# A change to a kernel

A Trainium2 kernel in raw Bass. Each change is traced through the code before it is run; then its result is given, and at the end why.

## The inputs

From the reference program:

~~~python
kernel_name = 'mk_seq_postln_d1_jaxref_r4_b59cee'
_drawn_inputs = setup_inputs
def setup_inputs(seed: int=0):
    np.random.seed(seed)
    _w = jnp.asarray
    def _L0_attn_setup():
        import jax, jax.numpy as jnp
        import numpy as np
        IN_FEATURES = 512
        HEAD_NUM = 64
        D = IN_FEATURES // HEAD_NUM
        SCALE = float(np.sqrt(D))
        key = jax.random.key(seed)
        ks = jax.random.split(key, 9)
        F = IN_FEATURES
        x = jax.random.normal(ks[0], (4, 256, F), dtype=jnp.float32)
        w = lambda k: jax.random.normal(k, (F, F), dtype=jnp.float32) * 0.02
        b = lambda k: jax.random.normal(k, (F,), dtype=jnp.float32) * 0.01
        return {'x': x, 'Wq': w(ks[1]), 'bq': b(ks[2]), 'Wk': w(ks[3]), 'bk': b(ks[4]), 'Wv': w(ks[5]), 'bv': b(ks[6]), 'Wo': w(ks[7]), 'bo': b(ks[8])}
    _L0_attn_in = _L0_attn_setup()
    def _L0_ffn_setup():
        import jax, jax.numpy as jnp
        import numpy as np
        TOPK = 6
        CAP = 256
        ROUTE_SCALE = 1.0
        key = jax.random.key(seed)
        k = jax.random.split(key, 6)
        B, T, C = (2, 512, 512)
        E, H, HS = (64, 64, 128)
        std = 0.01
        return {'x': jax.random.normal(k[0], (B, T, C), jnp.float32), 'w_gate': jax.random.normal(k[1], (C, E), jnp.float32) * std, 'w_shared_up': jax.random.normal(k[2], (C, 2 * HS), jnp.float32) * std, 'w_shared_down': jax.random.normal(k[3], (HS, C), jnp.float32) * std, 'w_up': jax.random.normal(k[4], (E, C, 2 * H), jnp.float32) * std, 'w_down': jax.random.normal(k[5], (E, H, C), jnp.float32) * std}
    _L0_ffn_in = _L0_ffn_setup()
    _d = {'L0_attn_x': _L0_attn_in['x'], 'L0_attn_Wq': _L0_attn_in['Wq'], 'L0_attn_bq': _L0_attn_in['bq'], 'L0_attn_Wk': _L0_attn_in['Wk'], 'L0_attn_bk': _L0_attn_in['bk'], 'L0_attn_Wv': _L0_attn_in['Wv'], 'L0_attn_bv': _L0_attn_in['bv'], 'L0_attn_Wo': _L0_attn_in['Wo'], 'L0_attn_bo': _L0_attn_in['bo'], 'L0_ffn_w_gate': _L0_ffn_in['w_gate'], 'L0_ffn_w_shared_up': _L0_ffn_in['w_shared_up'], 'L0_ffn_w_shared_down': _L0_ffn_in['w_shared_down'], 'L0_ffn_w_up': _L0_ffn_in['w_up'], 'L0_ffn_w_down': _L0_ffn_in['w_down']}
    _x0 = _d['L0_attn_x']
    _d['L0_attn_x'] = jax.random.normal(jax.random.fold_in(jax.random.key(seed), 1), (1, 2048, 512), dtype=_x0.dtype)
    del _x0
    return _d
def setup_inputs(seed=0):
    import zlib
    import numpy as np
    out = dict(_drawn_inputs(seed))
    spreads = {}
    factors = {'L0_attn_Wq': 8.0,
     'L0_attn_bq': 8.0,
     'L0_attn_Wk': 8.0,
     'L0_attn_bk': 8.0,
     'L0_attn_Wv': 7.693,
     'L0_attn_bv': 8.0,
     'L0_attn_Wo': 6.288,
     'L0_attn_bo': 5.907,
     'L0_ffn_w_gate': 8.0,
     'L0_ffn_w_shared_up': 8.0,
     'L0_ffn_w_shared_down': 8.0,
     'L0_ffn_w_up': 8.0,
     'L0_ffn_w_down': 8.0}
    for name, (base, spread) in spreads.items():
        noise = np.random.default_rng([zlib.crc32(name.encode()), seed]).standard_normal(out[name].shape)
        drawn = base * np.exp(spread * noise) if base else spread * noise
        out[name] = jnp.asarray(drawn.astype(out[name].dtype))
    for name, factor in factors.items():
        out[name] = (out[name] * factor).astype(out[name].dtype)
    return out
~~~

## The kernel

This version passes the check below. Parts that the changes do not touch are left out, as marked.

~~~python
from contextlib import ExitStack
import numpy as np
import concourse.bass as bass
from concourse import mybir
F32 = mybir.dt.float32
F32R = mybir.dt.float32r
BF16 = mybir.dt.bfloat16
U32 = mybir.dt.uint32
ALU = mybir.AluOpType
ACT = mybir.ActivationFunctionType
AX = mybir.AxisListType
P = 128
BANK = 512
# ... lines 14 to 24 left out
def build(nc, x, x_t, Wq, bq, Wk, bk, Wv, bv, Wo, bo, w_gate, w_sup, w_sdown, w_up, w_down, out):
    _, T, C = x.shape
    D = 64
    H = C // D
    SCALE = float(np.sqrt(8.0))
    E = w_gate.shape[2]
    HE = w_down.shape[1]
    HS = w_sdown.shape[0]
    KC = C // P
    TOPK, CAP, EPS = 6, 256, 1e-5
# ... lines 35 to 37 left out
    NCH = T // QC
# ... lines 39 to 44 left out
    ctx = ExitStack()
    with ctx:
        def sb(name, shape, dt=F32, stack=ctx):
            return stack.enter_context(nc.sbuf_tensor(name, shape, dt))
        def sem(name):
            return ctx.enter_context(nc.semaphore(name))
        def hbm(name, shape, dt=F32):
            return nc.dram_tensor(name, shape, dt).ap()
        q_hbm = hbm("q_hbm", (H // 2, 2, P, T))
        x1_hbm = hbm("x1_hbm", (T, C))
        disp_hbm = hbm("disp_hbm", (E * CAP, WITH))
# ... lines 56 to 58 left out
        pv_acc = ctx.enter_context(nc.psum_tensor("pv_acc", [P, BANK], F32))
        misc = ctx.enter_context(nc.psum_tensor("misc", [P, BANK], F32))
# ... lines 61 to 65 left out
        code_of = sb("code_of", [P, E], U32)
        att = ExitStack()
        rows_first = ExitStack()
# ... lines 69 to 71 left out
        rows_first.close()
        k_stack = sb("k_stack", [P, H, T], F32R, att)
        early = ExitStack()
        w_raw = [None] + [sb(f"w_raw{i}", [P, KC, C], F32, early) for i in (1, 2)]
        raw_k = ExitStack()
        w_raw[0] = sb("w_raw0", [P, KC, C], F32, raw_k)
        raw_k.close()
        q_hi = [sb("q_hi0", [P, 2 * BANK], F32R, early)]
        q_lo = [sb("q_lo0", [P, 2 * BANK], F32R, early)]
        q_hi.append(sb("q_hi1", [P, 2 * BANK], F32R, early))
        q_lo.append(sb("q_lo1", [P, 2 * BANK], F32R, early))
        x_lo = sb("x_lo", [P, NT, KC, P], F32R, early)
        early.close()
        v_pair = sb("v_pair", [P, NT, H, P], F32R, att)
        wo_sb = sb("wo_sb", [P, KC, C], F32, att)
        wg_sb = sb("wg_sb", [P, KC, E], F32, att)
        bo_all = sb("bo_all", [P, C], F32, att)
        before = sb("before", [P, P], BF16, att)
        ones_bf = sb("ones_bf", [P, P], BF16, att)
        iota_e = sb("iota_e", [P, E], F32, att)
        count_so_far = sb("count_so_far", [P, E], BF16, att)
# ... lines 93 to 95 left out
        pro = ExitStack()
# ... lines 97 to 99 left out
        v_rows = ExitStack()
        v_gap = sb("v_gap", [P, 2, C], F32, v_rows)
        v_plain = [sb(f"v_plain{i}", [P, 2, C], F32, v_rows) for i in range(2)]
        v_rows.close()
# ... lines 104 to 106 left out
        pro.close()
# ... lines 108 to 119 left out
        class Routing:
            def __init__(self, name):
# ... lines 122 to 125 left out
                self.score = sb(f"score{name}", [P, E], F32, att)
                self.top = sb(f"top{name}", [P, 8], F32, att)
                self.top_i = sb(f"top_i{name}", [P, 8], U32, att)
                self.picked = sb(f"picked{name}", [P, E], BF16, att)
            def over_turned(self, x1_t):
                self.x1_t = x1_t
                self.onehot = x1_t[:, 0:TOPK * E // P, :].rearrange("p a b -> p (a b)").rearrange(
                    "p (k e) -> p k e", e=E)
# ... lines 134 to 136 left out
        att.close()
        NB, NY, NU = 8, 4, 4
        late = ExitStack()
        rows_all = sb("rows_all", [P, NB, 2, WITH])
        rows = [rows_all[:, i, :, :] for i in range(NB)]
        sup_w = sb("sup_w", [P, KC, 2 * HS])
# ... lines 143 to 148 stand in the diff
        up_pairs.append(sb(f"up_pair{NB // 2 - 1}", [P, 2, KC, 2 * HE]))
        rows_hi = [sb(f"rows_hi{i}", [P, KC, CAP], F32R) for i in range(2)]
        rows_lo = [sb(f"rows_lo{i}", [P, KC, CAP], F32R) for i in range(2)]
        gate_e = [sb(f"gate_e{i}", [P, CAP]) for i in range(2)]
        gate_g = [sb(f"gate_g{i}", [P, CAP]) for i in range(2)]
        hid = [sb(f"hid{i}", [P, CAP]) for i in range(2)]
        base = sb("base", [P, NT, C])
        moe = ExitStack()
        down_w = [sb(f"down_w{i}", [2 * HE, C], F32, moe) for i in range(NB // 2)]
        y_out = [sb(f"y_out{i}", [P, 2, C], F32, moe) for i in range(NY)]
        up_hi = [sb(f"up_hi{i}", [P, KC, 2 * HE], F32R, moe) for i in range(NU)]
        up_lo = [sb(f"up_lo{i}", [P, KC, 2 * HE], F32R, moe) for i in range(NU)]
        row_at = sb("row_at", [P, 2 * E], U32, moe)
        hit = [sb(f"hit{i}", [P, 2, 2, TOPK], U32, moe) for i in range(2)]
        NP, ND = 13, 6
        rows_hi.append(sb("rows_hi2", [P, KC, CAP], F32R, moe))
        rows_lo.append(sb("rows_lo2", [P, KC, CAP], F32R, moe))
        up_pairs += [sb(f"up_pair{i}", [P, 2, KC, 2 * HE], F32, moe) for i in range(NB // 2, NP - 2)]
# ... lines 167 to 172 stand in the diff
        f_mv = hid[0][:, 12:12 + 2 * NT].rearrange("p (t n) -> p t n", n=2)
        f_rstd, f_shift = (hid[0][:, 44 + i * NT:44 + (i + 1) * NT] for i in range(2))
        g_const, g_lo, g_vlo, g_join, g_bias, g_root, g_count = (sem(f"pool_{n}") for n in (
# ... lines 176 to 180 left out
        p_flip, p_up, p_down = (sem(f"pe_{n}") for n in ("rows_turned", "up", "down"))
# ... lines 182 to 184 left out
        a_suphi, a_rhi, a_uphi, a_gate, a_y = (sem(f"act_{n}") for n in ("sup_hi", "rows_hi", "up_hi", "gate", "y"))
# ... lines 186 to 190 left out
        v_suplo, v_rlo, v_gate, v_hid, v_base, v_y = (sem(f"dve_{n}") for n in (
            "sup_lo", "rows_lo", "gate", "hid", "base", "y"))
# ... lines 193 to 196 left out
        d_bias, d_bv, d_once, d_wo, d_zero, d_sup = (sem(f"dma_{n}") for n in (
            "bias", "bv", "once", "wo", "zero", "sup"))
        d_qst, d_q = [sem(f"dma_q_store{i}") for i in range(2)], [sem(f"dma_q{i}") for i in range(2)]
# ... lines 200 to 206 stand in the diff
        d_down = [sem(f"dma_down{b}") for b in range(ND)]
        d_yzero, d_fill = sem("dma_y_zero"), sem("dma_zero_block")
# ... lines 209 to 214 left out
        NS = NT // 2
        V_LATE = 2
# ... lines 217 to 231 stand in the diff
        for s in range(LAST + LAG):
            takes += ([("turn", s - LAG)] if s >= LAG else []) + ([("scores", s)] if s < LAST else [])
            takes += [("v", NS - V_LATE + s)] if s < V_LATE else []
        for n in range(-LEAD, NI + 1):
# ... lines 236 to 239 left out
        for kind in ("flip", "up", "down"):
            takes += [(kind, NI + d) for d in range(DEFER)]
# ... lines 242 to 244 left out
        def wait_bank(e, take, bank):
# ... lines 246 to 256 left out
            elif kind == "turn" and bank == 0:
# ... lines 258 to 262 left out
            elif kind == "flip":
                e.wait_ge(v_rlo, n + 1)
            elif kind == "up":
                e.wait_ge(v_hid, n + 1)
            elif n < SH or n >= NI:
                e.wait_ge(v_base, n + 1 if n < SH else n - E + 1)
# ... lines 269 to 280 left out
        def y_made(e, g, t):
            if t or g % 2:
                e.wait_ge(a_y, g + 1)
            else:
# ... lines 285 to 294 stand in the diff
            if n >= SH + NY:
                e.wait_ge(d_y[n % NY], 32 * ((n - SH) // NY))
        def y_pair(n):
            return n + 1 if n == NI - 2 else SH + 2 * ((n - SH) // 2) + 2
        def x_piece(i):
            return (0, slice(i, i + 1)) if i < KC else (i - KC + 1, slice(0, KC))
        def w_piece(i):
            return (0, slice(i, i + 1)) if i < KC else (i - KC + 1, slice(0, KC))
# ... lines 303 to 311 left out
        AHEAD, K_ROUTE, END = NB - 1, 16, NCH - 1
# ... lines 313 to 343 left out
        def bank_of(c, j):
            return pv_acc if c == END and j else misc
        def after(n, part):
            return 3 * (n + LEAD) + part
        def split_at(n):
            g = n if n < NU else n + NU - SH if n >= SH else -1
            return range(g, g + 1) if 0 <= g < E else range(0)
        def group_of(n):
            return n if n < SH - 1 else NS - 1 if n == SH - 1 else n - NI + SH - 1
        def rows_of_item(n):
            return group_of(n) if n < SH else n - NI if n >= NI else (n - SH) % NB
        def rows_in(e, n):
            b = rows_of_item(n)
            g = E + b if n >= NI else n - SH if n >= SH else -NB
# ... lines 358 to 367 left out
        def load_rows(e, n):
            b = rows_of_item(n)
            if n >= NI:
                rows_free(e, b, E + b)
# ... lines 372 to 410 left out
        def load_down(e, pair):
# ... lines 412 to 416 left out
            else:
                e.wait_ge(p_down, y_pair(SH + 2 * (pair - ND)))
# ... lines 419 to 437 left out
        def sync(e):
# ... lines 439 to 465 left out
            for n in range(8):
                pair, g = divmod(n, 2)
                e.wait_ge(v_qlo, n + 1)
                for part, src in ((0, q_hi[g]), (1, q_lo[g])):
                    e.dma_start(q_hbm[pair, part, :, g * 2 * BANK:(g + 1) * 2 * BANK],
# ... lines 471 to 473 left out
            def load_q(m):
                c, h = divmod(m, H)
# ... lines 476 to 478 left out
                for half in (slice(0, D), slice(D, P)):
# ... lines 480 to 519 left out
            for s in range(LAST + LAG + 2):
# ... lines 521 to 523 left out
                mv, uv = divmod(s - LAG - 1, STEPS)
                if mv >= 0 and uv == STEPS - 1:
                    e.wait_ge(v_scaled, mv + 1)
                    e.dma_start(moved[0:D, :], scaled[D:P, :]).then_inc(d_moved, 16)
                    if mv % H == H - 1 and mv // H < END:
                        jobs.append(chunk_end(mv // H))
                mj, uj = divmod(s - LAG - 2, STEPS)
# ... lines 531 to 541 left out
                elif 2 * STEPS <= s < 2 * STEPS + E - Z_EARLY:
                    zero_disp(range(Z_EARLY + s - 2 * STEPS, Z_EARLY + s - 2 * STEPS + 1))
                elif s % 4 == 0 and E <= s < E + 4 * NZ:
                    e.dma_start(y_pieces[(s - E) // 4], zero_hbm[:, 0:2 * C]).then_inc(d_yzero, 16)
# ... lines 546 to 550 left out
            for pair in range(NB // 2, ND):
# ... lines 552 to 556 left out
            for n in range(SH - 2, NI):
                while loaded < NI and loaded <= n + (AHEAD if loaded < SH + NB else NB + 1):
                    load_rows(e, loaded)
                    loaded += 1
                for pair in range(ups, min(E // 2, (n + 2 * NP - SH + 4) // 2)):
# ... lines 562 to 568 stand in the diff
            e.wait_ge(d_yzero, 16 * NZ)
            for b in range(NY):
                e.wait_ge(d_y[b], 32 * (E // NY))
            for u in range(NT):
# ... lines 573 to 576 left out
                else:
                    for i in range(PIECES):
                        two = slice(2 * i, 2 * i + 2)
# ... lines 580 to 583 left out
        def gpsimd(e):
# ... lines 585 to 591 left out
            e.iota(iota_e[:, :], [[1, E]], base=0, channel_multiplier=0, allow_small_or_imprecise_dtypes=True)
            e.iota(code_row[:, :, :], [[P * TOPK, NT], [1, TOPK]], base=CODE_0, channel_multiplier=TOPK,
                   allow_small_or_imprecise_dtypes=True)
            e.iota(code_of[:, :], [[CODE_E, E]], base=CODE_0, channel_multiplier=0)
# ... lines 596 to 599 left out
            for g in range(NS):
                e.wait_ge(a_vhi, 2 * g + 2)
                src = v_plain[g % 2][:, 0, :].rearrange("p (h c) -> p h c", h=H)
                e.tensor_tensor(v_pair[:, 2 * g, :, D:P], src, v_pair[:, 2 * g, :, 0:D].bitcast(F32),
                                ALU.subtract).then_inc(g_vlo, 1)
# ... lines 605 to 616 left out
            def scatter(c, j, k):
                if k == 0:
                    e.wait_ge(v_code, 2 * c + j + 1)
                e.indirect_dma_start(
                    disp_hbm, bass.IndirectOffsetOnAxis(scat[j][:, k:k + 1], 0), sent_of_chunk(c, j), None,
                    bounds_check=E * CAP - 1, oob_is_err=False).then_inc(d_scat[j], 16)
            def chunk_end(c):
# ... lines 624 to 632 left out
                if c == 0:
                    e.wait_ge(d_zero, 16 * E)
# ... lines 635 to 663 left out
            for s in range(LAST + LAG + 2):
                r = s - LAG
                if 0 <= r < LAST and r % 2:
                    m, u = divmod(r, STEPS)
                    e.wait_ge(a_copy, r // 2 + 1)
                    e.tensor_tensor(p_lo[1][:, 2:4, :], prob[:, m % 2, :, (4 * u + 2) * P:(4 * u + 4) * P],
                                    p_hi[1][:, 2:4, :].bitcast(F32), ALU.subtract).then_inc(g_lo, 1)
                side_step(jobs)
                mv, uv = divmod(s - LAG - 1, STEPS)
                if mv >= 0 and uv == STEPS - 1 and mv % H == H - 1 and mv // H < END:
                    jobs.append(chunk_end(mv // H))
# ... lines 675 to 692 left out
            for n in range(-LEAD, NI + 1):
                for g in split_at(n):
                    if not low_by_dve(g):
# ... lines 696 to 698 left out
                        e.tensor_tensor(up_lo[g % NU][:, :, :], up_w(g),
                                        up_hi[g % NU][:, :, :].bitcast(F32), ALU.subtract).then_inc(g_wlo, 1)
# ... lines 701 to 725 left out
        def scalar(e):
# ... lines 727 to 742 left out
            for n in range(8):
# ... lines 744 to 747 left out
                for odd in range(2):
                    hi = slice(odd * D, (odd + 1) * D)
                    e.activation(k_stack[hi, 2 * pair + odd, g * 2 * BANK:(g + 1) * 2 * BANK],
                                 slot_of_take("k", n)[hi, :], ACT.Identity,
                                 bias=bias_k[hi, pair:pair + 1]).then_inc(a_khi, 1)
# ... lines 753 to 782 left out
            def raise_score(c, j):
                e.wait_ge(p_gate, 2 * c + j + 1)
                e.activation(routing_of(c, j).score[:, :], bank_of(c, j)[:, 0:E], ACT.Exp,
# ... lines 786 to 807 left out
            for s in range(LAST + LAG + 2):
                r = s - LAG
                m, u = divmod(r, STEPS)
                if 0 <= r < LAST:
# ... lines 812 to 815 left out
                    for half in range(2):
                        two = slice(2 * half, 2 * half + 2)
# ... lines 818 to 823 left out
                mv, uv = divmod(s - LAG - 1, STEPS)
                if mv >= 0 and uv == STEPS - 1 and mv % H == H - 1 and mv // H < END:
                    jobs.append(chunk_end(mv // H))
# ... lines 827 to 830 left out
                if 3 <= s < LAST + 3:
                    me, ue = divmod(s - 3, STEPS)
                    half, j = divmod(ue, QT)
# ... lines 834 to 838 left out
                if 0 <= r < LAST and u == 3:
# ... lines 840 to 842 left out
                    e.activation(scaled[:, :], misc[:, 0:QC], ACT.Copy).then_inc(a_spread, 1)
            attention_over(e)
            jobs = [last_end(END)]
            for n in range(-LEAD, NI + 1):
                for f in flips_at(n):
# ... lines 848 to 850 left out
                    e.activation(rows_hi[f % LEAD][:, :, :],
# ... lines 852 to 860 left out
                if 0 <= i < NI:
# ... lines 862 to 868 left out
                    else:
                        e.activation(gate_e[o][0:width, :], gate, ACT.Silu).then_inc(a_gate, 1)
                side_step(jobs)
# ... lines 872 to 878 stand in the diff
                side_step(jobs)
# ... lines 880 to 886 stand in the diff
                width, gate = up_parts(i)[:2]
                e.wait_ge(p_up, i + 1)
                e.wait_ge(v_hid, i - 1)
# ... lines 890 to 912 left out
        def diag(u, k):
            return rows[DEFER + u % 2][:, 0, k * P:(k + 1) * P]
        def comb(u):
            return slots[u // 2 % 3][:, (u % 2) * BANK:(u % 2 + 1) * BANK]
        def up_parts(n):
# ... lines 918 to 925 stand in the diff
                e.wait_ge(a_whi, i + 1)
                e.tensor_tensor(w_lo[m % 2][:, ks, :], w_raw[m][:, ks, :], w_hi[m % 2][:, ks, :].bitcast(F32),
                                ALU.subtract).then_inc(v_wlo, 1)
            def split_x(i):
                g, ks = x_piece(i)
                four = slice(4 * g, 4 * g + 4)
                e.wait_ge(a_xhi, i + 1)
                e.tensor_tensor(x_lo[:, four, ks, :].rearrange("p t k q -> p k t q"),
                                x_raw[g][:, ks, :].rearrange("p k (t q) -> p k t q", t=4),
                                x_hi[:, four, ks, :].bitcast(F32).rearrange("p t k q -> p k t q"),
                                ALU.subtract).then_inc(v_xlo, 1)
# ... lines 937 to 941 left out
            for n in range(8):
                g, pair = divmod(n, H // 2)
                tok = slice(g * 2 * BANK, (g + 1) * 2 * BANK)
                for odd in range(2):
                    h, hi, lo = 2 * pair + odd, slice(odd * D, (odd + 1) * D), slice((1 - odd) * D, (2 - odd) * D)
                    e.wait_ge(a_khi, 2 * n + odd + 1)
                    e.scalar_tensor_tensor(
                        out=k_stack[lo, h, tok], in0=slot_of_take("k", n)[hi, :], scalar=bias_k[hi, pair:pair + 1],
                        in1=k_stack[hi, h, tok].bitcast(F32), op0=ALU.add, op1=ALU.subtract).then_inc(v_klo, 1)
# ... lines 951 to 955 left out
            for n in range(8):
                pair, g = divmod(n, 2)
                e.wait_ge(a_qhi, n + 1)
                e.scalar_tensor_tensor(
                    out=q_lo[g][:, :], in0=slot_of_take("q", n)[:, :], scalar=bias_q[:, pair:pair + 1],
                    in1=q_hi[g][:, :].bitcast(F32), op0=ALU.add, op1=ALU.subtract).then_inc(v_qlo, 1)
# ... lines 962 to 970 left out
            def low_v(g):
                e.wait_ge(a_vhi, 2 * g + 2)
                e.tensor_tensor(v_pair[:, 2 * g + 1, :, D:P],
                                v_plain[g % 2][:, 1, :].rearrange("p (h c) -> p h c", h=H),
                                v_pair[:, 2 * g + 1, :, 0:D].bitcast(F32), ALU.subtract).then_inc(v_vlo, 1)
# ... lines 976 to 992 left out
            def normalize(c, j):
                e.wait_ge(g_root, 2 * c + j + 1)
                to = rows_of_chunk(c, j)
                e.tensor_scalar(to, to, mean_var[j][:, 0:1], rstd[j][:, 0:1],
                                ALU.subtract, ALU.mult).then_inc(v_norm, 1)
            def score_experts(c, j):
                own, done, at = routing_of(c, j), v_route[j], K_ROUTE * c
                e.wait_ge(a_score, 2 * c + j + 1)
                e.tensor_scalar(own.score[:, :], own.score[:, :], 1.0, None, ALU.add).then_inc(done, 1)
                e.wait_ge(done, at + 1)
                e.reciprocal(own.score[:, :], own.score[:, :]).then_inc(done, 1)
            def choose(c, j):
                own, done, at = routing_of(c, j), v_route[j], K_ROUTE * c
                e.wait_ge(done, at + 2)
                e.max(own.top[:, :], own.score[:, :]).then_inc(done, 1)
                e.wait_ge(done, at + 3)
                e.max_index(own.top_i[:, :], own.top[:, :], own.score[:, :]).then_inc(done, 1)
                e.wait_ge(done, at + 4)
                e.tensor_copy(own.top_f[:, :], own.top_i[:, 0:TOPK]).then_inc(done, 1)
            def mark(c, j):
                own, done, at = routing_of(c, j), v_route[j], K_ROUTE * c
                e.wait_ge(done, at + 5)
                e.wait_ge(p_gate, 2 * c + j + 1)
                e.tensor_tensor(
                    own.onehot[:, :, :], iota_e[:, :].unsqueeze(1).to_broadcast([P, TOPK, E]),
                    own.top_f[:, :].unsqueeze(2).to_broadcast([P, TOPK, E]), ALU.is_equal).then_inc(done, 1)
            def mark_any(c, j):
                own, done, at = routing_of(c, j), v_route[j], K_ROUTE * c
                e.wait_ge(done, at + 6)
# ... lines 1022 to 1029 left out
            def pick_rank(c, j):
                own, done = routing_of(c, j), v_route[j]
                e.wait_ge(p_rank, 2 * c + j + 1)
                e.tensor_tensor(own.onehot[:, :, :], own.onehot[:, :, :],
                                bank_of(c, j)[:, 0:E].unsqueeze(1).to_broadcast([P, TOPK, E]),
                                ALU.mult).then_inc(done, 1)
            def find_place(c, j):
                own, done, at = routing_of(c, j), v_route[j], K_ROUTE * c
                e.wait_ge(done, at + 8)
                e.tensor_reduce(own.place[:, :], own.onehot[:, :, :], AX.X, ALU.add).then_inc(done, 1)
            def find_slots(c, j):
                own, done, at = routing_of(c, j), v_route[j], K_ROUTE * c
                e.wait_ge(done, at + 9)
# ... lines 1043 to 1046 left out
                e.wait_ge(done, at + 11)
                e.wait_ge(d_scat[j], 16 * TOPK * c)
                e.tensor_tensor(scat[j][:, :], own.slot_f[:, :], own.over[:, :], ALU.add).then_inc(done, 1)
            def sum_top(c, j):
                own, done, at = routing_of(c, j), v_route[j], K_ROUTE * c
                e.tensor_reduce(own.top_sum[:, :], own.top[:, 0:TOPK], AX.X, ALU.add).then_inc(done, 1)
                e.wait_ge(done, at + 13)
                e.reciprocal(own.top_sum[:, :], own.top_sum[:, :]).then_inc(done, 1)
            def share(c, j):
                own, done, at = routing_of(c, j), v_route[j], K_ROUTE * c
                e.wait_ge(done, at + 14)
                e.tensor_scalar(own.top[:, 0:TOPK], own.top[:, 0:TOPK], own.top_sum[:, 0:1], None,
                                ALU.mult).then_inc(done, 1)
            def keep_weights(c, j):
                own = routing_of(c, j)
                e.wait_ge(v_route[j], K_ROUTE * c + 15)
                e.scalar_tensor_tensor(out=weight_of[:, 2 * c + j, :], in0=own.place[:, :], scalar=float(CAP),
                                       in1=own.top[:, 0:TOPK], op0=ALU.is_lt, op1=ALU.mult).then_inc(v_route[j], 1)
            def route(c, j, clock, start):
                for tick, part in ((6, score_experts), (8, choose), (10, mark), (12, mark_any), (15, pick_rank),
                                   (16, write_codes), (17, find_place), (19, find_slots), (21, sum_top), (23, share)):
                    yield from clock(start + tick)
                    part(c, j)
            def last_end(c):
# ... lines 1071 to 1077 left out
                for j, choice, slots in ((0, after(-1, 2), after(-1, 2)), (1, after(0, 1), after(0, 2))):
# ... lines 1079 to 1081 left out
                    for part in (score_experts, choose, mark, mark_any, write_codes):
                        part(c, j)
                    yield from to(slots)
                    for part in (pick_rank, find_place, find_slots):
                        part(c, j)
                yield from to(after(1, 1))
                for j in range(2):
                    for part in (sum_top, share, keep_weights):
                        part(c, j)
# ... lines 1091 to 1112 left out
            for s in range(LAST + LAG + 2):
                side_step(jobs)
                r = s - LAG
                m, u = divmod(r, STEPS)
                if 0 <= r < LAST:
                    b = u % 2
                    view = slot_of_take("turn", r)[:, :].rearrange("p (t q) -> p t q", t=4)
                    for half in range(2 - u % 2):
                        two = slice(2 * half, 2 * half + 2)
                        e.wait_ge(a_phi, 2 * r + half + 1)
                        e.tensor_tensor(p_lo[b][:, two, :], view[:, two, :], p_hi[b][:, two, :].bitcast(F32),
                                        ALU.subtract).then_inc(v_lo, 1)
                mv, uv = divmod(s - LAG - 1, STEPS)
                if mv >= 0 and uv == STEPS - 1:
# ... lines 1127 to 1130 left out
                    e.tensor_tensor(scaled[:, :], pv_acc[:, 0:QC], scaled[:, :], ALU.mult).then_inc(v_scaled, 1)
                    if mv % H == H - 1 and mv // H < END:
                        jobs.append(chunk_end(mv // H))
                if s == LAST + 5:
                    e.wait_ge(a_suphi, 1)
                    e.tensor_tensor(sup_lo[:, :, :], sup_w[:, :, :], sup_hi[:, :, :].bitcast(F32),
                                    ALU.subtract).then_inc(v_suplo, 1)
                if s < LAST:
                    ms, us = divmod(s, STEPS)
                    half, j = divmod(us, QT)
# ... lines 1141 to 1163 left out
            def add_base(n):
                group = group_of(n)
                e.wait_ge(p_down, n + 1)
# ... lines 1167 to 1171 left out
            for n in range(-LEAD, NI + 1):
                for f in flips_at(n):
                    e.wait_ge(a_rhi, f + 1)
# ... lines 1175 to 1181 stand in the diff
                                    code_of[:, 2 * pair:2 * pair + 2].unsqueeze(2).unsqueeze(3).to_broadcast(
                                        [P, 2, 2, TOPK]), ALU.bitwise_xor).then_inc(v_rowat, 1)
                    e.wait_ge(v_rowat, 2 * pair + 1)
# ... lines 1185 to 1189 left out
                if 0 <= i < NI:
# ... lines 1191 to 1200 left out
                    else:
                        e.tensor_tensor(target, gate_e[o][0:width, :], value, ALU.mult).then_inc(v_hid, 1)
                side_step(jobs)
# ... lines 1204 to 1210 stand in the diff
                for g in split_at(n):
                    if low_by_dve(g):
                        e.wait_ge(a_uphi, g + 1)
                        e.wait_ge(p_up, SH + g - NU + 1)
                        e.tensor_tensor(up_lo[g % NU][:, :, :], up_w(g),
                                        up_hi[g % NU][:, :, :].bitcast(F32), ALU.subtract).then_inc(v_uplo, 1)
# ... lines 1217 to 1225 stand in the diff
                hid_free(e, i)
                e.tensor_tensor(target, gate_e[i % 2][0:width, :], value, ALU.mult).then_inc(v_hid, 1)
            for i in range(NI, NI + DEFER):
# ... lines 1229 to 1245 left out
            for n, part in enumerate(FINAL):
                tiles, done = slice(part.start, part.stop), measured(n) - 2
                for u in part:
# ... lines 1249 to 1256 left out
                for u in part:
                    measure_out(u, done - 2 * (part.stop - u))
                e.wait_ge(v_fin, done)
                e.tensor_scalar(f_mv[:, tiles, 1], f_mv[:, tiles, 1], EPS, None, ALU.add).then_inc(v_fin, 1)
                if LAST_TILE in part:
                    e.wait_ge(g_froot, 2 * n + 1)
                    e.tensor_scalar(base[:, LAST_TILE, :], base[:, LAST_TILE, :], f_mv[:, LAST_TILE, 0:1],
                                    f_rstd[:, LAST_TILE:LAST_TILE + 1], ALU.subtract, ALU.mult).then_inc(v_last, 1)
                else:
                    e.tensor_scalar(f_shift[:, tiles], f_mv[:, tiles, 0], -1.0, None, ALU.mult).then_inc(v_fin, 1)
        def tensor(e):
            def three_products(dst, weights, moving, done=None, first=lambda k: None):
                for k in range(KC):
                    first(k)
                    for n, (a, b) in enumerate(((0, 0), (0, 1), (1, 0))):
                        made = e.matmul(dst, weights[a](k), moving[b](k), start=(k, n) == (0, 0),
                                        stop=(k, n) == (KC - 1, 2))
                if done is not None:
                    made.then_inc(done, 1)
            def project(name, n, g, pair, w, halves=(0, 1)):
# ... lines 1277 to 1284 left out
                cols = slice(pair * P, (pair + 1) * P)
                for half in halves:
                    four = slice((2 * g + half) * 4, (2 * g + half + 1) * 4)
                    dst = slot[:, half * BANK:(half + 1) * BANK].rearrange("p (t q) -> p t q", t=4)
                    three_products(dst, [lambda k: w_hi[w][:, k, cols], lambda k: w_lo[w][:, k, cols]],
# ... lines 1290 to 1300 left out
            def make_v(g):
                wait_bank(e, ("v", g), 0)
                for t in range(2):
                    three_products(slot_of_take("v", g)[:, t * BANK:(t + 1) * BANK],
# ... lines 1305 to 1309 left out
            misc_read, late_read = [], [(v_scaled, NCH * H)]
            def reads_of(c, j):
                return late_read if c == END and j else misc_read
            def wait_misc(reads=misc_read):
                if reads:
                    e.wait_ge(*reads[-1])
            def out_project(c, j):
# ... lines 1317 to 1324 left out
                reads_of(c, j).append((v_resid, 2 * c + j + 1))
            def turn_x1(c, j):
# ... lines 1327 to 1332 left out
                reads_of(c, j).append((a_x1t, 2 * c + j + 1))
# ... lines 1334 to 1340 left out
            def rank(c, j):
                bank = bank_of(c, j)
# ... lines 1343 to 1346 left out
                e.matmul(bank[:, 0:E], ones_bf[:, :], count_so_far[:, :], start=False, stop=True).then_inc(p_rank, 1)
# ... lines 1348 to 1378 left out
            for s in range(LAST + LAG + 2):
                r = s - LAG
                m, u = divmod(r, STEPS)
# ... lines 1382 to 1392 left out
                if s < LAST:
                    ms, us = divmod(s, STEPS)
                    half, j = divmod(us, QT)
                    slot, qs = slot_of_take("scores", s), q_stack[ms % 2]
                    e.wait_ge(d_q[ms % 2], 32 * (ms // 2 + 1))
                    for n in range(2):
                        wait_bank(e, ("scores", s), n)
                        keys = slice(half * HALF + n * BANK, half * HALF + (n + 1) * BANK)
                        for part in range(2):
                            made = e.matmul(slot[:, n * BANK:(n + 1) * BANK], qs[:, part, j * P:(j + 1) * P],
                                            k_stack[:, ms % H, keys], start=part == 0, stop=part == 1)
# ... lines 1404 to 1408 left out
                mv, uv = divmod(rv, STEPS)
                if rv >= 0 and rv < LAST:
# ... lines 1411 to 1417 left out
                    for t in range(4):
# ... lines 1419 to 1425 left out
                        for part, src in enumerate((p_hi[b], p_lo[b])):
                            made = e.matmul(pv_acc[:, 0:QC], v_pair[:, kt, mv % H, :], src[:, t, :],
                                            start=kt == 0 and part == 0, stop=kt == NT - 1 and part == 1)
                    made.then_inc(p_pv, 1)
                    if uv == STEPS - 1 and mv % H == H - 1 and mv // H < END:
                        jobs.append(chunk_end(mv // H))
                side_step(jobs)
                if 0 <= r < LAST and u == 3:
                    e.wait_ge(v_inv, m + 1)
                    wait_misc()
                    for j in range(QT):
                        made = e.transpose(misc[:, j * P:(j + 1) * P], row_inv[:, j:j + 1].to_broadcast([P, P]),
                                           ident[:, :])
                    made.then_inc(p_spread, 1)
                    misc_read.append((a_spread, m + 1))
# ... lines 1441 to 1452 left out
            def rows_split(b):
                return [lambda k: rows_hi[b][:, k, :], lambda k: rows_lo[b][:, k, :]]
            def shared_up(i, b):
                e.wait_ge(v_rlo, i + 1)
                e.wait_ge(v_suplo, 1)
                wait_bank(e, ("up", i), 0)
                wait_bank(e, ("up", i), 1)
                for half in range(2):
                    cols = slice(half * HS, (half + 1) * HS)
                    three_products(slot_of_take("up", i)[:, half * CAP:(half + 1) * CAP],
                                   [lambda k: sup_hi[:, k, cols], lambda k: sup_lo[:, k, cols]], rows_split(b),
                                   p_up if half else None)
            def expert_up(i):
                e.wait_ge(v_rlo, i + 1)
# ... lines 1467 to 1476 stand in the diff
                wait_bank(e, ("down", n), 0)
                wait_bank(e, ("down", n), 1)
                e.wait_ge(v_hid, n + 1)
                for t in range(2):
                    made = e.matmul(slot[:, t * BANK:(t + 1) * BANK], hid[n % 2][:, t * P:(t + 1) * P],
                                    sdown_w[:, :], start=True, stop=True)
                made.then_inc(p_down, 1)
            def expert_down(items):
                pair = (items[0] - SH) // 2
                e.wait_ge(d_down[pair % ND], 16 * (pair // ND + 1))
                for i in items:
                    wait_bank(e, ("down", i), 0)
                    wait_bank(e, ("down", i), 1)
# ... lines 1490 to 1496 stand in the diff
                        if t:
                            made.then_inc(p_down, 1)
            jobs = [last_end(END)]
            for n in range(-LEAD, NI + 1):
# ... lines 1501 to 1512 stand in the diff
                side_step(jobs)
# ... lines 1514 to 1520 stand in the diff
            e.wait_ge(v_y, E // 2)
            e.wait_ge(a_y, E)
# ... lines 1523 to 1545 left out
def kernel(**inputs):
# ... lines 1547 to 1552 left out
    def pass_in(name, a):
        a = np.ascontiguousarray(a)
        arrays[name] = a
        args.append(nc.dram_tensor(name, a.shape, mybir.dt.from_np(a.dtype), kind="ExternalInput").ap())
# ... lines 1557 to 1567 left out
    for i, (shape, dtype) in enumerate(_OUTS):
        dt = mybir.dt.from_np(np.dtype(dtype))
        args.append(nc.dram_tensor(f"out_{i}", shape, dt, kind="ExternalOutput").ap())
# ... lines 1571 to 1573 left out
~~~

## The check

Each version is built for the chip and then run in the instruction-level simulator with its race detector on. The run must end, and the outputs must be finite and agree with the reference within bounds. A version can fail by a data race, a semaphore race, a deadlock, NaN or inf, wrong values, a read of memory that it has not written, or a refusal by the build. The simulator fills memory that was never written with NaN and refuses most reads of bytes that still belong to an earlier tile.

## Change 1, to the kernel above

~~~diff
--- before.py
+++ after.py
@@ -143,6 +143,9 @@
         sdown_w = sb("sdown_w", [HS, C])
         sup_hi = sb("sup_hi", [P, KC, 2 * HS], F32R)
         sup_lo = sb("sup_lo", [P, KC, 2 * HS], F32R)
+        behind = ExitStack()
+        rows_behind = [sb(f"rows_behind_{part}", [P, KC, CAP], F32R, behind) for part in ("hi", "lo")]
+        behind.close()
         up_pairs = [sb(f"up_pair{i}", [P, 2, KC, 2 * HE]) for i in range(NB // 2 - 1)]
         routings[1].over_turned(sb("x1_t_late", [P, KC, P], F32, late))
         late.close()
@@ -167,6 +170,9 @@
         down_w += [sb(f"down_w{i}", [2 * HE, C], F32, moe) for i in range(NB // 2, ND)]
         up_pairs += [sb(f"up_pair{i}", [P, 2, KC, 2 * HE], F32, moe) for i in range(NP - 2, NP)]
         moe.close()
+        rows_hi.append(rows_behind[0])
+        rows_lo.append(rows_behind[1])
+        LATE_ROWS = (0, 1, 3)
         NG, BY_PE = 7, 3
         got = [sb(f"got{i}", [P, TOPK, C]) for i in range(NG)]
         f_stats = hid[0][:, 0:12].rearrange("p (t n) -> p t n", t=2)
@@ -200,7 +206,7 @@
         d_moved, d_feats, d_st, d_st_late = (sem(f"dma_{n}") for n in ("moved", "feats", "x1_store", "x1_store_late"))
         d_scat = [sem(f"dma_scatter{j}") for j in range(2)]
         d_resid = [sem(f"dma_resid{j}") for j in range(QT)]
-        DEFER = 2
+        DEFER = 3
         SH = NT // 2 - DEFER
         NI = SH + E
         d_r, d_up = [sem(f"dma_rows{b}") for b in range(NB)], [sem(f"dma_up{b}") for b in range(NP)]
@@ -217,15 +223,11 @@
         def outputs_at(n):
             if n >= NI - 1:
                 return range(n - 1, n)
-            return range(n - 2, n) if n >= SH + 2 and n % 2 == 0 else range(0)
+            return range(n - 2, n) if n >= SH + 2 and (n - SH) % 2 == 0 else range(0)
         LEAD = 3
         def flips_at(n):
-            if n == SH - 3:
-                return range(0)
-            if n == SH - 2:
-                return range(SH, SH + 1)
-            if n == SH - 1:
-                return range(SH + 1, SH + 3)
+            if SH - 3 <= n < SH:
+                return range(SH, SH + 3) if n == SH - 1 else range(0)
             return range(n + LEAD, min(n + LEAD + 1, NI))
         takes = [("k", n) for n in range(8)]
         takes += [("q", n) for n in range(8)] + [("v", g) for g in range(NS - V_LATE)]
@@ -285,10 +287,10 @@
                 e.wait_ge(v_y, g // 2 + 1)
         def hid_free(e, n):
             if n >= NI:
-                e.wait_ge(p_down, NI)
+                e.wait_ge(p_down, max(NI, n - 1))
             elif n >= SH:
                 pair = (n - SH) // 2
-                e.wait_ge(p_down, SH - 1 if pair == 0 else SH + 2 * (pair - 1))
+                e.wait_ge(p_down, SH - 1 + SH % 2 if pair == 0 else SH + 2 * (pair - 1))
             elif n >= 2:
                 e.wait_ge(p_down, n - 1)
         def y_free(e, n):
@@ -562,7 +564,7 @@
                     load_up(e, pair)
                     ups = pair + 1
                 pair = (n - SH) // 2 + ND - 2
-                if n % 2 == 0 and ND <= pair < E // 2:
+                if (n - SH) % 2 == 0 and ND <= pair < E // 2:
                     load_down(e, pair)
             for d in range(DEFER):
                 load_rows(e, NI + d)
@@ -872,7 +874,7 @@
                 for i in outputs_at(n):
                     e.wait_ge(p_down, y_pair(i))
                     y_free(e, i)
-                    halves = slice(1 - i % 2, 2)
+                    halves = slice(1 - (i - SH) % 2, 2)
                     e.activation(y_out[i % NY][:, halves, :],
                                  slot_of_take("down", i)[:, :].rearrange("p (t n) -> p t n", t=2)[:, halves, :],
                                  ACT.Copy).then_inc(a_y, 1)
@@ -880,7 +882,7 @@
             for d in range(DEFER):
                 e.wait_ge(p_flip, NI + d + 1)
                 e.wait_ge(p_up, NI)
-                e.activation(rows_hi[d][:, :, :],
+                e.activation(rows_hi[LATE_ROWS[d]][:, :, :],
                              slot_of_take("flip", NI + d)[:, :].rearrange("p (k q) -> p k q", k=KC),
                              ACT.Copy).then_inc(a_rhi, 1)
             for i in range(NI, NI + DEFER):
@@ -918,8 +920,9 @@
             if n < SH or n >= NI:
                 bank = slot_of_take("up", n)
                 return HS, bank[:, CAP:2 * CAP], bank[:, 0:CAP], hid[n % 2][:, :]
-            bank, pair = (pv_acc, misc)[n % 2], (n - SH) // 2
-            return HE, bank[0:HE, 0:CAP], bank[HE:2 * HE, 0:CAP], hid[pair % 2][(n % 2) * HE:(n % 2 + 1) * HE, :]
+            pair, odd = divmod(n - SH, 2)
+            bank = (pv_acc, misc)[odd]
+            return HE, bank[0:HE, 0:CAP], bank[HE:2 * HE, 0:CAP], hid[pair % 2][odd * HE:(odd + 1) * HE, :]
         def vector(e):
             def split_weights(i):
                 m, ks = w_piece(i)
@@ -1175,7 +1178,7 @@
                     e.tensor_tensor(rows_lo[f % LEAD][:, :, :],
                                     slot_of_take("flip", f)[:, :].rearrange("p (k q) -> p k q", k=KC),
                                     rows_hi[f % LEAD][:, :, :].bitcast(F32), ALU.subtract).then_inc(v_rlo, 1)
-                    if f < SH or f % 2 == 0:
+                    if f < SH or (f - SH) % 2 == 0:
                         continue
                     pair, b = (f - SH) // 2, rows_of_item(f - 1)
                     e.tensor_tensor(hit[pair % 2][:, :, :, :], rows_all[:, b:b + 2, :, C:WITH].bitcast(U32),
@@ -1204,7 +1207,7 @@
                 if 0 <= n < SH:
                     add_base(n)
                 for i in outputs_at(n):
-                    if i % 2 == 0:
+                    if (i - SH) % 2 == 0:
                         e.wait_ge(p_down, y_pair(i))
                         y_free(e, i)
                         e.tensor_copy(y_out[i % NY][:, 0, :], slot_of_take("down", i)[:, 0:BANK]).then_inc(v_y, 1)
@@ -1217,9 +1220,9 @@
                 side_step(jobs)
             for d in range(DEFER):
                 e.wait_ge(a_rhi, NI + d + 1)
-                e.tensor_tensor(rows_lo[d][:, :, :],
+                e.tensor_tensor(rows_lo[LATE_ROWS[d]][:, :, :],
                                 slot_of_take("flip", NI + d)[:, :].rearrange("p (k q) -> p k q", k=KC),
-                                rows_hi[d][:, :, :].bitcast(F32), ALU.subtract).then_inc(v_rlo, 1)
+                                rows_hi[LATE_ROWS[d]][:, :, :].bitcast(F32), ALU.subtract).then_inc(v_rlo, 1)
             for i in range(NI, NI + DEFER):
                 width, gate, value, target = up_parts(i)
                 e.wait_ge(a_gate, i + 1)
@@ -1467,10 +1470,10 @@
                 if i >= SH + 2:
                     e.wait_ge(v_hid, i - 1)
                 else:
-                    wait_misc((late_read, misc_read)[i % 2])
+                    wait_misc((late_read, misc_read)[(i - SH) % 2])
                 low_made(e, i - SH)
                 w = (i - SH) % NU
-                three_products((pv_acc, misc)[i % 2][:, 0:CAP],
+                three_products((pv_acc, misc)[(i - SH) % 2][:, 0:CAP],
                                [lambda k: up_hi[w][:, k, :], lambda k: up_lo[w][:, k, :]], rows_split(i % LEAD), p_up)
             def shared_down(n):
                 slot = slot_of_take("down", n)
@@ -1490,7 +1493,7 @@
                 e.wait_ge(v_hid, items[-1] + 1)
                 for t in range(2):
                     for i in items:
-                        at = slice(i % 2 * HE, (i % 2 + 1) * HE)
+                        at = slice((i - SH) % 2 * HE, ((i - SH) % 2 + 1) * HE)
                         made = e.matmul(slot_of_take("down", i)[:, t * BANK:(t + 1) * BANK],
                                         hid[pair % 2][at, t * P:(t + 1) * P], down_w[pair % ND][at, :],
                                         start=True, stop=True)
@@ -1501,12 +1504,14 @@
                 for f in flips_at(n):
                     flip(f)
                 side_step(jobs)
+                if n == SH - 1:
+                    shared_down(n)
                 if 0 <= n + 1 < SH:
                     shared_up(n + 1, (n + 1) % LEAD)
                 elif SH <= n + 1 < NI:
                     expert_up(n + 1)
                 side_step(jobs)
-                if 0 <= n < SH:
+                if 0 <= n < SH - 1:
                     shared_down(n)
                 if outputs_at(n):
                     expert_down(outputs_at(n))
@@ -1514,7 +1519,7 @@
             for d in range(DEFER):
                 flip(NI + d)
             for d in range(DEFER):
-                shared_up(NI + d, d)
+                shared_up(NI + d, LATE_ROWS[d])
             for d in range(DEFER):
                 shared_down(NI + d)
             e.wait_ge(v_base, NS)
~~~

### Trace

1. The diff, in order.
   - New `rows_behind` hi/lo, F32R [P, KC, CAP], on a stack closed before `up_pair0`. They are appended as `rows_hi[3]`/`rows_lo[3]`, and `LATE_ROWS = (0, 1, 3)`.
   - `DEFER` goes from 2 to 3, so SH goes 6→5 and NI 70→69.
   - `outputs_at` and `flips_at` change. `hid_free` changes its `p_down` counts.
   - Parity becomes `(n - SH) % 2` in the down loads, ACT halves, `up_parts`, row codes, DVE output, `expert_up` banks and `expert_down` partitions.
   - The late items use `LATE_ROWS`.
   - `shared_down(SH-1)` moves ahead of `expert_up(SH)`.

2. Space and aliasing of `rows_behind`. One part is 4·256·4 = 4096 bytes per partition, 8192 for both. `up_pair0` to `up_pair2` are 2·4·128·4 = 4096 each, 12288 in all, and take the same start after `behind.close()`. The peak does not grow. Hi lies on `up_pair0`, lo on `up_pair1`.

3. Can the late write meet a live `up_pair0` or `up_pair1`? Pairs 0..31 rotate over NP=13, so the last pairs in slots 0 and 1 are 26 and 27, experts 52..55. ACT does `e.wait_ge(p_up, NI)` before writing `rows_hi[LATE_ROWS[d]]`. Each `expert_up` runs `low_made` first, so `p_up` = 69 means every split had read its weights, and their loads had landed before that. DVE writes lo after `a_rhi` NI+d+1, which ACT raises after that wait. PE reads after `v_rlo`. The bytes are written under the same name before the read. Closed.

4. Why index 3 and not 2: `rows_hi2` is in `moe`, whose bytes `got` reuses. Late items 69, 70, 71 use 0, 1, 3, none of them in `moe`. `got` starts where `moe` started, above `base`, so it does not touch `up_pair0`.

5. Groups. Items 0..3 give groups 0..3. Item 4 gives group 7. Items 69..71 give n-NI+SH-1 = 4, 5, 6. All eight appear once. Late rows go to rows 0..2, and `diag` uses rows[3] and rows[4], which are disjoint. The last experts there are 59 and 60. The waits before `diag` and inside `rows_in`/`rows_free` are left out.

6. Flips. n=-3..1 gives 0..4; n=2 and 3 give none; n=4 gives 5, 6, 7; n=5 gives 8. No gap. Buffers: 5→2, 6→0, 7→1. Buffer 1 was last used by item 4, whose `shared_up` is issued at n=3, before the flips of n=4. No wait on a later instruction arises.

7. PSUM slots around n=4. Tensor takes: up4, down3, flip5, flip6, flip7, down4. The rotation `slots[u // 2 % 3]` suggests three slots.
   - flip6 reuses up4 and needs `v_hid` 5, raised at n=3.
   - flip7 reuses down3 and needs `v_base` 4, from `add_base(3)` at n=3.
   - down4 reuses flip5 and needs `v_rlo` 6, raised by DVE in the flip part of n=4.
   Does moving `shared_down` disturb the take order? The expert up at SH uses `pv_acc`, not a slot, so down4 keeps its place after the flips.

8. `hid`. Shared item 4 uses hid[0]; expert pair 0 (items 5, 6) also uses hid[0]. `hid_free` waits `SH - 1 + SH % 2` = 5, meaning `shared_down(4)` complete. Could this hang? DVE waits at n=4 for item 5 before `add_base(4)`. PE issues `shared_down(4)` earlier at n=4; it needs `v_hid` 5 (done at n=3) and the bank of step 7. No cycle. Pair 1 uses hid[1] with a wait of 5; item 3 needed only 4. Pair 2 waits for 7, pair 0 done.

9. Late `hid`: item 69→hid[1], 70→hid[0], 71→hid[1]. Waits are max(69, 68) = 69, 69, and 70. For 71, `p_down` 70 is `shared_down(69)`, so the reuse is ordered. PE issues all three ups and then down 69, which needs only `v_hid` 70. ACT waits `v_hid` i-1 = 70 at i=71, after item 69. No hang. `up_parts` for items ≥ NI still returns both halves of the bank and the whole of `hid[n % 2]`.

10. Expert banks. Item 5→`pv_acc` with `late_read`; item 6→`misc` with `misc_read`; item 7 returns to `pv_acc` with `v_hid` 6, item 5's reader finished. `up_parts` picks the same bank through `odd`. Target partitions are 0..63 and 64..127, and `expert_down` slices `(i - SH) % 2 * HE` identically in `hid` and `down_w`. DVE/PE collision on one bank, which the Trainium skill says the chip does not arbitrate, is covered by these waits.

11. Outputs. n=7→5,6; n=9→7,8; n=67→65,66; n=68→67; n=69→68. Each expert appears once. `y_pair(67)` = 68, correct for the single down; `y_pair(68)` = 69. ACT halves: even g takes half 1, DVE half 0; odd g ACT takes both. `y_made` asks `a_y` for t or odd g, else `v_y` g//2+1, which matches. `y_free(9)` waits `d_y[1]` ≥ 32, item 5's store; the final 32·16 per buffer holds, since 64 experts divide evenly over four.

12. Row codes. f=6 gives pair 0, b = `rows_of_item(5)` = 0, slice 0:2. f=68 gives pair 31, b = 62%8 = 6, slice 6:8. In bounds.

13. Loads. At n=SH-2=3 the up range is (3+26-5+4)//2 = 14, the same as (4+26-6+4)//2 formerly. Row loads reach n+7 = SH+5, also unchanged relative to SH. `load_down` starts when n-SH = 0 mod 2, with pair (n-SH)//2+4, so pairs 6..31 are each met once.

14. Split timing. `split_at` gives g=0..3 for n=0..3, none at n=4, g=4 at n=5. Overwriting `up_hi[0]` waits `p_up` SH+0+1 = 6, and `expert_up(5)` is issued at n=4. Reachable.

15. Last chunk. Item 4 now flips at n=1 and needs group 7. Is the last chunk ready by then? On DVE the choices for j=0 and 1 sit at `after(-1, 2)` and `after(0, 1)`, so the x1 they score exists before n=1's flips. The lines that hold item 4's flip for it are left out. The final reads of `misc` and `pv_acc` by routing fall by n≈0, before `expert_up(5)` at n=4.

16. Tail. `add_base` for the late downs raises `v_base` to n-E+1 = 6, 7, 8; five early adds precede, so the counts match and `v_base` NS=8 is reached. Late takes flip×3, up×3, down×3 rotate over three slots, each needing only the stage before it.

17. Forecast: no fault follows from the printed lines. The riskiest new access is the late write of `rows_behind` over `up_pair0` and `up_pair1`, closed by `e.wait_ge(p_up, NI)`. What remains open is any parity or buffer count in unprinted lines, such as `rows_free` for buffer 4, now without a shared item.

Verdict before the run: it passes the check (chance of passing: 79 in 100).

### Result

The version passed the check. It also gave the right result on a Trainium2 chip.

## Why change 1 passed

A near version failed with a data race:

~~~text
RaceCondition: Single-core race (core 0)
WRITE(got3) without proper synchronization with prior op READ(rows_hi2) which is DVE instruction #1515, but this WRITE is only synchronized with DVE instructions through #1512. The current op is SDMA packets on HWDGE queue of SP (qSPDynamicHW) engines 0,1,2,3,4,5,6,7,8,9,10,11,12,13,14,15 (#542 on engine 0).
Prior Instruction I-9974 : DVE TensorTensor wait:S[act_rows_hi]>=72 out=[dt.float32r@rows_lo2_set:[[1024, 128], [1, 1024]]] in=[dt.float32@slot0_set:[[1024, 128], [1, 1024]], dt.float32@rows_hi2_set:[[1024, 128], [1, 1024]]] op=AluOpType.subtract  update:S[dve_rows_lo]++1
[cut]
~~~

From that version to this one:

~~~diff
--- before.py
+++ after.py
@@ -144,4 +144,7 @@
         sup_hi = sb("sup_hi", [P, KC, 2 * HS], F32R)
         sup_lo = sb("sup_lo", [P, KC, 2 * HS], F32R)
+        behind = ExitStack()
+        rows_behind = [sb(f"rows_behind_{part}", [P, KC, CAP], F32R, behind) for part in ("hi", "lo")]
+        behind.close()
         up_pairs = [sb(f"up_pair{i}", [P, 2, KC, 2 * HE]) for i in range(NB // 2 - 1)]
         routings[1].over_turned(sb("x1_t_late", [P, KC, P], F32, late))
@@ -168,4 +171,7 @@
         up_pairs += [sb(f"up_pair{i}", [P, 2, KC, 2 * HE], F32, moe) for i in range(NP - 2, NP)]
         moe.close()
+        rows_hi.append(rows_behind[0])
+        rows_lo.append(rows_behind[1])
+        LATE_ROWS = (0, 1, 3)
         NG, BY_PE = 7, 3
         got = [sb(f"got{i}", [P, TOPK, C]) for i in range(NG)]
@@ -877,5 +883,5 @@
                 e.wait_ge(p_flip, NI + d + 1)
                 e.wait_ge(p_up, NI)
-                e.activation(rows_hi[d][:, :, :],
+                e.activation(rows_hi[LATE_ROWS[d]][:, :, :],
                              slot_of_take("flip", NI + d)[:, :].rearrange("p (k q) -> p k q", k=KC),
                              ACT.Copy).then_inc(a_rhi, 1)
@@ -1215,7 +1221,7 @@
             for d in range(DEFER):
                 e.wait_ge(a_rhi, NI + d + 1)
-                e.tensor_tensor(rows_lo[d][:, :, :],
+                e.tensor_tensor(rows_lo[LATE_ROWS[d]][:, :, :],
                                 slot_of_take("flip", NI + d)[:, :].rearrange("p (k q) -> p k q", k=KC),
-                                rows_hi[d][:, :, :].bitcast(F32), ALU.subtract).then_inc(v_rlo, 1)
+                                rows_hi[LATE_ROWS[d]][:, :, :].bitcast(F32), ALU.subtract).then_inc(v_rlo, 1)
             for i in range(NI, NI + DEFER):
                 width, gate, value, target = up_parts(i)
@@ -1514,5 +1520,5 @@
                 flip(NI + d)
             for d in range(DEFER):
-                shared_up(NI + d, d)
+                shared_up(NI + d, LATE_ROWS[d])
             for d in range(DEFER):
                 shared_down(NI + d)
~~~

The deciding rule comes from the message and the code's allocation. `got` takes space released by `moe.close()`, so any late access to a `moe` buffer must be ordered before the `got` loads.

`rows_hi2` and `rows_lo2` are allocated in `moe`. With `DEFER = 3`, a plain index `d` sends the third late item to them. The near version's message names that pair: SP's DMA write of `got3` against the DVE read of `rows_hi2`. That write was synchronized with DVE only through #1512, while the read is #1515. Its wait, `act_rows_hi` >= 72, is `NI + d + 1` = 69 + 2 + 1, the third late item.

Here `LATE_ROWS = (0, 1, 3)` sends that item to `rows_behind`. Hi and lo, 4096 bytes each, lie on `up_pair0` and `up_pair1`, allocated before `base` and outside `moe`, where no `got` tile reaches. ACT, DVE and PE all use the same index.

The new neighbours are the weights. Slots 0 and 1 last hold pairs 26 and 27. ACT's `e.wait_ge(p_up, NI)` requires all 5 + 64 ups, and each of the 64 expert ups is preceded by `low_made`. DVE follows through `a_rhi`, PE through `v_rlo`. The near version already had the `p_up` wait; the move of buffer made it guard the weight bytes too.

The trace in hindsight. The forecast was right. Steps 3 and 4 decided it: step 4 saw that index 2 is a `moe` buffer whose bytes `got` reuses, and step 3 closed the new overlay with `p_up` = 69. Step 17 left open `rows_free` for buffer 4; the simulator result settles it for the check, and the separate chip result shows a right output there. Step 3's `low_made` and step 5's `diag` waits rest partly on left-out lines, as does step 15's readiness of the last chunk.

To carry over. When a change defers one more item past the point where a scoped stack is closed and its space reused, check which scope that item's buffer belongs to. If it moves onto other bytes, find the wait that retires their last readers.
